# A change to a kernel

A Trainium2 kernel in raw Bass. Each change is traced through the code before it is run; then its result is given, and at the end why.

## The inputs

From the reference program:

~~~python
kernel_name = 'mk_flamingo_gated_d2_seqx_r4_b286a4'
~~~

The reference program's inputs, by name, type and shape:

~~~text
x: float32 [4, 1024, 256]
ctx_1024: float32 [4, 77, 256]
mask_BxS_ff1: float32 [4, 1024]
mask_BxS2_ik0: int32 [4, 77]
g_xattn: float32 [2]
g_ffn: float32 [2]
L0_xattn_Ws: float32 [256, 256]
L0_xattn_W: float32 [256, 256]
L0_xattn_w: float32 [256, 1]
L0_xattn_b: float32 [1, 256]
L0_xattn_Wcw: float32 [1, 256]
L0_xattn_bcw: float32 [1]
L0_xattn_Wcb: float32 [1, 256]
L0_xattn_bcb: float32 [1]
L0_ffn_W: float32 [256, 256]
L0_ffn_b: float32 [256]
L0_ffn_lora_down: float32 [4, 100]
L0_ffn_lora_up: float32 [50, 4]
L0_ffn_down_aux: float32 [100, 256]
L0_ffn_up_aux: float32 [256, 50]
L1_xattn_Wq: float32 [256, 256]
L1_xattn_bq: float32 [256]
L1_xattn_Wk: float32 [256, 256]
L1_xattn_bk: float32 [256]
L1_xattn_Wv: float32 [256, 256]
L1_xattn_bv: float32 [256]
L1_xattn_Wo: float32 [256, 256]
L1_xattn_bo: float32 [256]
L1_ffn_router_w: float32 [16, 256]
L1_ffn_bias: float32 [16]
L1_ffn_gate_w: float32 [16, 256, 256]
L1_ffn_up_w: float32 [16, 256, 256]
L1_ffn_down_w: float32 [16, 256, 256]
L1_ffn_sh_gate_w: float32 [256, 512]
L1_ffn_sh_up_w: float32 [256, 512]
L1_ffn_sh_down_w: float32 [512, 256]
~~~

## The kernel

This version passes the check below. Parts that the changes do not touch are left out, as marked.

~~~python
from contextlib import ExitStack
from dataclasses import dataclass
import numpy as np
import concourse.bass as bass
from concourse import mybir
F32 = mybir.dt.float32
F16 = mybir.dt.float16
I32 = mybir.dt.int32
ALU = mybir.AluOpType
ACT = mybir.ActivationFunctionType
AX = mybir.AxisListType.X
P = 128
D = 256
KC = D // P
B, S, TXT = 4, 1024, 77
TOK = 512
NT = TOK // P
STEPS = B * S // TOK
HALVES = S // TOK
HEADS, DH = 16, 16
HC = P // DH
PAIRS = HC * TXT
PH = PAIRS // 2
PCH = -(-PAIRS // P)
ROWS = [min(P, PAIRS - P * k) for k in range(PCH)]
GRP = -(-TXT // 4)
SL = 4 * GRP
E, NG, EPG, TOPG, TOPK = 16, 4, 4, 2, 4
EX = E + 2
NEG = -1e30
SCALE = 2.5
EPS = 1e-5
HRING = 3
SETS = 2 * GRP
SLOTS = 3 * EX
SOFT, FILM, KV, KVN, X1, LN2, LN2T, LIN, LN3, LN3T, QPROJ, PEAK, PEAKT, SCORES, PV, OT, WO, LN4, LN4T, ROUTE = (
    1, 4, 6, 5, 8, 9, 12, 14, 15, 18, 20, 22, 30, (31, 36), (35, 41), 42, 44, 45, 48, 50)
PEAK_SLOTS = [PEAK + u for u in range(NT * KC)]
SCORE_SLOTS = [first + k // 2 for first in SCORES for k in range(PCH)]
ROUTE_SLOTS = [ROUTE, ROUTE + 2, ROUTE + 3]
CHOOSE = 3
NORM1, NORM1T, FEAT, COPY = 0, 3, 5, 6
PRELUDE = [48, 49, 51, 53, 53]
PRELUDE0 = [42, 43, 45, 47, 53]
PHASES = [NORM1, NORM1 + 1, NORM1T, FEAT, COPY]
BUSY = (LN2T, LN3T, QPROJ, SCORES[0], SCORES[0] + 1, SCORES[0] + 2, SCORES[1], SCORES[1] + 1, OT, LN4T, PRELUDE[2])
# ... lines 47 to 50 left out
    def __init__(self, t):
        self.t, self.half = t, t % HALVES
    def at(self, per, k):
        return self.t * per + k
    def batch_at(self, per, k):
        return self.t // HALVES * per + k
    def batch(self):
        return self.t // HALVES
GROUPS = STEPS // 2
CHUNKS = 2 * NT
BLOCKS = 48
NPAIR = BLOCKS // 2
ROWS_G = BLOCKS * P
WORDS = NPAIR
PLACE = 4
XS = 47
SCATTER = 5
XGRING = 3
COMB = 5
LAST = STEPS + 2
FINAL = 12
SILU, PROD, HIGH, LOW, DOWN, ADD, KEEP, STORE = 1, 2, 4, 5, 8, 9, 11, 12
BEHIND = 2
ADD_LAG = 9
ROWS_RING = 8
# ... lines 76 to 94 left out
    def routed(s, u, g):
        p = nxt[g]
        nxt[g] += 1
        units.append(Unit(len(units), s * SLOTS + 3 * u, True, g=g, pair=p, r=g * NPAIR + p))
# ... lines 99 to 134 left out
UNITS = plan()
START = {v.at: v for v in UNITS}
OF_R = {v.r: v for v in UNITS if v.routed}
OF_S = {(v.tile, v.e, v.f): v for v in UNITS if not v.routed}
ENTRIES = [(v, b) for v in UNITS for b in range(len(v.entries))]
def began(T, lag):
    return START.get(T - lag)
def hid_free(v):
    return v.y_ps[1] if v.y_ps else UNITS[v.n + 1].y_ps[1]
def entry_free(n):
    v, b = ENTRIES[n]
    return v.y_ps[b] if v.routed else v.y_ps[1]
def group_stored(g):
    return [max(v.stored for v in UNITS if v.routed and v.g <= g and v.n % 4 == n) for n in range(4)]
def tanh_slots(st):
    return TANH_SLOTS1 if st.t == 1 else TANH_SLOTS
def on_dve(last, st):
    return st.t <= last
def preludes(i, sc):
    if sc is None or sc.t == STEPS - 1:
        return []
    slots = PRELUDE if sc.t else PRELUDE0
    return [(phase, Tile(sc.t + 1)) for phase, at in zip(PHASES, slots) if at == i]
class Chain:
    def __init__(self, eng, sem):
        self.eng, self.sem, self.n = eng, sem, 0
    def link(self, ins):
        ins.then_inc(self.sem, 1)
        self.n += 1
        self.eng.wait_ge(self.sem, self.n)
def build(nc, a, out):
    ctx = ExitStack()
    with ctx:
        ctx.enter_context(nc.allow_non_contiguous_dma(reason="small vectors and matrices, once"))
        def sb(name, shape, dt=F32):
            return ctx.enter_context(nc.sbuf_tensor(name, shape, dt))
        def sem(name):
            return ctx.enter_context(nc.semaphore(name))
        gate_hi, gate_lo, up_hi, up_lo = (sb(n, [P, EX, KC, D], F16) for n in
                                          ("gate_hi", "gate_lo", "up_hi", "up_lo"))
        down_dram = nc.dram_tensor("down_split", [EX, P, 2 * KC * D], F16, kind="Internal").ap()
        xs_dram = [nc.dram_tensor(f"xs_rows{n}", [ROWS_G, 2 * D], F16, kind="Internal").ap() for n in range(2)]
        y_dram = [nc.dram_tensor(f"y_rows{n}", [ROWS_G, D], F32, kind="Internal").ap() for n in range(GROUPS)]
        x_part = nc.dram_tensor("x_part", [STEPS, P, NT * D], F32, kind="Internal").ap()
        down = sb("down", [P, 4, 2, KC, D], F16)
        w_dram = nc.dram_tensor("w_split", [4, P, 2 * KC * D], F16, kind="Internal").ap()
# ... lines 181 to 216 left out
        peak = sb("peak", [P, NT, 32])
        peakT = sb("peakT", [P, TOK], F16)
        inv = sb("inv", [P, KC, NT, HC])
        smax, sden, snum = sb("smax", [P, NT]), sb("sden", [P, NT]), sb("snum", [P, 2, NT])
# ... lines 221 to 230 left out
        before = sb("before", [P, P], F16)
# ... lines 232 to 288 left out
        RING = len(stage)
        wq_tmp, wo_tmp = (t[:, :, :].rearrange("p k t -> p (k t)").rearrange("p (h k d) -> p h k d", h=2, k=KC) for t in (qT_hi, qT_lo))
        psF = ctx.enter_context(nc.psum_tensor("psF", [P, 3, 512], F32))
        psE = ctx.enter_context(nc.psum_tensor("psE", [P, 3, 512], F32))
        psY = ctx.enter_context(nc.psum_tensor("psY", [P, 2, 512], F32))
        RHO = 2
        consts = sem("consts")
        x_loaded = [sem("x_loaded0"), sem("x_loaded1")]
        xscan_loaded = sem("xscan_loaded")
# ... lines 298 to 305 left out
        slots_ready, ids_ready, scattered = sem("slots_ready"), sem("ids_ready"), sem("scattered")
        zero_filled = sem("zero_filled")
        xg_loaded = [sem(f"xg_loaded{n}") for n in range(XGRING)]
        y_stored = [sem(f"y_stored{n}") for n in range(4)]
# ... lines 310 to 351 left out
        def w256(w):
            return w.rearrange("(k p) n -> p k n", p=P)
        def expert(e, what):
            if e < E:
                return w256(a[f"L1_ffn_{what}_w"][e])
            s = e - E
            if what == "down":
                return w256(a["L1_ffn_sh_down_w"][s * D:(s + 1) * D, :])
            return w256(a[f"L1_ffn_sh_{what}_w"][:, s * D:(s + 1) * D])
        staged = [(e, what) for e in range(EX) for what in ("gate", "up", "down")]
        def run(prelude, slot):
            if prelude:
                for phase in PHASES:
                    prelude(phase, Tile(0))
            for s in range(LAST + 1):
                for i in range(SLOTS):
                    slot(i, s, Tile(s) if s < STEPS else None, Tile(s - 1) if 0 < s <= STEPS else None)
            for i in range(FINAL):
                slot(i, LAST + 1, None, None)
        def place_due(i, s):
            g = (s - 3) // 2
            return g if i == PLACE and s % 2 and 0 <= g < GROUPS else None
        def chunk_due(i, s, lag):
            g, c = (s - 6) // 2, (i - lag) // COMB
            due = s % 2 == 0 and 0 <= g < GROUPS - 1 and i >= lag and (i - lag) % COMB == 0 and c < CHUNKS
            return (g, c, g * CHUNKS + c) if due else None
        def gathers_before(n):
            return TOPK * (n // ROWS_RING - 1)
        def add_lag(s):
            return COMB - 2 if s == 6 else ADD_LAG
        def kv_stage(i, sc, st):
            if st is None:
                return (sc, i - KV0) if sc and sc.t == 0 else (None, 0)
            return (st, i - KV) if st.half == 0 and st.t else (None, 0)
        def kv_parts(n):
            if n < 4:
                c, cut = n // 2, slice(n % 2 * PH, (n % 2 + 1) * PH)
                return K_lo[:, c, cut], K_hi[:, c, cut], kv32[:, n % 2, 0:PH]
            m, rows = n - 4, ROWS[n - 4]
            return (V_lo[0:rows, m], V_hi[0:rows, m, :, 0:P],
                    kv32[0:rows, n % 2, 0:D].rearrange("p (c d) -> p c d", c=KC))
        block = ctx.enter_context(nc.Block())
        @block.sync
        def _(sp):
            def load_x(st):
                if st.t >= 2:
                    sp.wait_ge(part_stored[st.half], st.batch_at(16, 0))
                sp.dma_start(x[:, st.half], xv[st.t]).then_inc(x_loaded[st.half], 16)
            def load_scan(st):
                if st.t:
                    sp.wait_ge(xn_scan, st.at(1, 0))
                if st.t == STEPS - 1:
                    sp.wait_ge(added, CHUNKS)
                sp.dma_start(xscan[:, :, :], xv[st.t]).then_inc(xscan_loaded, 16)
# ... lines 406 to 413 left out
                sp.dma_start(dst, w256(a[name])).then_inc(small_loaded[n], 16)
            for n, name in enumerate(("Wcw", "Wcb")):
                sp.dma_start(wc_cols[:, n, :], a[f"L0_xattn_{name}"].rearrange("o (k p) -> p (o k)", p=P)).then_inc(wc_loaded, 16)
            for n, name in enumerate(("bcw", "bcb")):
                sp.dma_start(bc_row[:, n:n + 1], a[f"L0_xattn_{name}"].partition_broadcast(P)).then_inc(wc_loaded, 16)
            sp.dma_start(mask_int, a["mask_BxS2_ik0"].partition_broadcast(P)).then_inc(wc_loaded, 16)
            sp.dma_start(up_rows, a["L0_ffn_up_aux"].rearrange("(c p) u -> p c u", p=P)).then_inc(lora_loaded, 16)
            sp.dma_start(lora_dT[0:100], a["L0_ffn_lora_down"].rearrange("r d -> d r")).then_inc(lora_loaded, 16)
            sp.dma_start(lora_uT[0:4], a["L0_ffn_lora_up"].rearrange("u r -> r u")).then_inc(lora_loaded, 16)
            sp.dma_start(down_aux[0:100], a["L0_ffn_down_aux"]).then_inc(lora_loaded, 16)
            sp.dma_start(rw_rows[0:E], a["L1_ffn_router_w"].rearrange("e (k p) -> e k p", k=KC)).then_inc(lora_loaded, 16)
            for n, name in enumerate(("g_xattn", "g_ffn")):
                sp.dma_start(gains[:, 2 * n:2 * n + 2], a[name].partition_broadcast(P)).then_inc(rows_loaded, 16)
            for dst, name in ((bq, "L1_xattn_bq"), (bk, "L1_xattn_bk")):
                sp.dma_start(dst[:, :], a[name].rearrange("(k p) -> p k", p=P)).then_inc(rows_loaded, 16)
            for dst, name in ((b1_row, "L0_ffn_b"), (bo_row, "L1_xattn_bo"), (bv_row, "L1_xattn_bv"), (rbias, "L1_ffn_bias")):
                sp.dma_start(dst[:, :], a[name].partition_broadcast(P)).then_inc(rows_loaded, 16)
            load_scan(Tile(1))
            sp.wait_ge(setup_pe, 2)
            load_x(Tile(0))
            load_x(Tile(1))
            for n in range(len(staged) + RING):
                if n >= RING:
                    sp.wait_ge(split_done, n - RING + 1)
                    e, what = staged[n - RING]
                    if what == "down":
                        sp.dma_start(down_dram[e], hid[:, e % 4].rearrange("p a t -> p (a t)")).then_inc(down_stored[e % 4], 16)
                if n == RING + 14:
                    sp.wait_ge(setup_dve, 6)
                    for m, src in enumerate((w_lin[:, :, :, :], wo_tmp, wq_tmp, w_scan[:, :, :, :])):
                        sp.dma_start(w_dram[m], src.rearrange("p h k d -> p (h k d)")).then_inc(w_stored, 16)
                if n < len(staged):
                    e, what = staged[n]
                    sp.dma_start(stage[n % RING].rearrange("p (k d) -> p k d", k=KC), expert(e, what)).then_inc(stage_loaded[n % RING], 16)
            for n in range(4):
                sp.wait_ge(down_stored[n], 16 * len(range(n, EX, 4)))
            sp.wait_ge(consts, 11)
            zeros = peakT[2 * 32:P, :].unsqueeze(1)
            for rows in xs_dram:
                sp.dma_start(rows.rearrange("(n p) c -> p n c", p=P // 2),
                             zeros.to_broadcast([P // 2, ROWS_G // (P // 2), 2 * D])).then_inc(zero_filled, 16)
            def load_w(dst, m, loaded):
                sp.dma_start(dst[:, :, :, :].rearrange("p h k d -> p (h k d)"), w_dram[m]).then_inc(loaded, 16)
            def slot(i, s, sc, st):
                T = s * SLOTS + i
                if st and i == 2:
                    if st.t == 0:
                        sp.wait_ge(w_stored, 64)
                    sp.wait_ge(feat_ps, min(s + 1, STEPS))
                    load_w(w_scan, 2, w_scan_loaded)
                    if st.t:
                        sp.wait_ge(wo_ps, st.at(2, 0))
                        load_w(w_lin, 0, w_lin_loaded)
                if st and i == 18:
                    sp.wait_ge(lin_ps, st.at(2, 2))
                    load_w(w_lin, 1, w_lin_loaded)
                if st and i == 26 and s <= STEPS - 2:
                    sp.wait_ge(q_ps, st.at(2, 2))
                    load_w(w_scan, 3, w_scan_loaded)
                v = began(T, -6)
                if v and v.routed:
                    if v.pair == 0:
                        sp.wait_ge(scattered, 16 * CHUNKS * TOPK * (v.g + 1))
                    if v.r >= XGRING:
                        sp.wait_ge(up_ps, OF_R[v.r - XGRING].n + 1)
                    sp.dma_start_transpose(xg[:, v.r % XGRING], xs_dram[v.g % 2][v.pair * 2 * P:(v.pair + 1) * 2 * P, :]).then_inc(
                        xg_loaded[v.r % XGRING], 16)
                v = began(T, 3)
                if v and v.entries:
                    if v.routed:
                        if v.pair == 0:
                            sp.wait_ge(ids_ready, v.g + 1)
                        word = sp.value_load(ids[0:1, v.g % 2, v.pair:v.pair + 1])
                    for b, n in enumerate(v.entries):
                        if n >= 4:
                            sp.wait_ge(y_ps, entry_free(n - 4))
                        dst = down[:, n % 4].rearrange("p a b c -> p (a b c)")
# ... lines 491 to 497 left out
                if v and v.routed:
                    sp.wait_ge(y_used, v.y_used[0])
                    rows = y_dram[v.g][v.pair * 2 * P:(v.pair + 1) * 2 * P, :].rearrange("(b p) d -> p b d", p=P)
                    sp.dma_start(rows, y_out[v.n % 4].rearrange("p (b d) -> p b d", b=2)).then_inc(y_stored[v.n % 4], 16)
                if sc and 1 <= sc.t < STEPS - 1 and i == (44 if sc.t == STEPS - 2 else 3):
                    load_scan(Tile(s + 1))
# ... lines 504 to 529 left out
        def _(pool):
# ... lines 531 to 533 left out
            pool.affine_select(out=ident[:, :], in_=ident[:, :], compare_op=ALU.not_equal, fill=1.0,
                               base=0, pattern=[[-1, P]], channel_multiplier=1).then_inc(consts, 1)
            cn.link(pool.memset(wslide[:, :, :], 0.0))
            pool.wait_ge(text_loaded, 64)
            for k in range(KC):
                last = pool.tensor_tensor(wslide[:, k, 31:32], wslide[:, k, 31:32], wcol[:, k:k + 1], ALU.add)
            last.then_inc(consts, 1)
            cn.link(pool.memset(head_mask[:, :, :], 1.0))
            cn.link(pool.affine_select(out=head_mask[:, :, :], in_=head_mask[:, :, :], compare_op=ALU.is_ge, fill=0.0,
                                       base=0, pattern=[[-DH, HC], [0, TXT]], channel_multiplier=1))
            pool.affine_select(out=head_mask[:, :, :], in_=head_mask[:, :, :], compare_op=ALU.is_ge, fill=0.0,
                               base=DH - 1, pattern=[[DH, HC], [0, TXT]], channel_multiplier=-1).then_inc(consts, 1)
            cn.link(pool.memset(pair_mask[:, :, :, :], 1.0))
            cn.link(pool.affine_select(out=pair_mask[:, :, :, :], in_=pair_mask[:, :, :, :], compare_op=ALU.is_ge, fill=0.0,
                                       base=0, pattern=[[P, PCH], [-TXT, HC], [0, DH]], channel_multiplier=1))
            pool.affine_select(out=pair_mask[:, :, :, :], in_=pair_mask[:, :, :, :], compare_op=ALU.is_ge, fill=0.0,
                               base=TXT - 1, pattern=[[-P, PCH], [TXT, HC], [0, DH]], channel_multiplier=-1).then_inc(consts, 1)
            cn.link(pool.memset(head_sel[:, :, :, :], 0.0))
            pool.affine_select(out=head_sel[:, :, :, :], in_=head_sel[:, :, :, :], compare_op=ALU.not_equal, fill=1.0,
                               base=0, pattern=[[-HC, KC], [-1, HC], [0, TXT]], channel_multiplier=1).then_inc(consts, 1)
            cn.link(pool.memset(lower[:, :, :], 1.0))
            pool.affine_select(out=lower[:, :, :], in_=lower[:, :, :], compare_op=ALU.is_ge, fill=0.0,
                               base=-1, pattern=[[1, E], [-1, E]], channel_multiplier=0).then_inc(consts, 1)
            last = pool.tensor_copy(V_hi[:, :, :, P:P + HC], pair_mask[:, :, :, 0].unsqueeze(2).to_broadcast([P, PCH, KC, HC]))
            last.then_inc(consts, 1)
            pool.memset(peak[:, :, :], 0.0).then_inc(consts, 1)
            pool.memset(peakT[:, :], 0.0).then_inc(consts, 1)
            cn.link(pool.memset(ones[:, :], 1.0))
            pool.affine_select(out=before[:, :], in_=ones[:, :], compare_op=ALU.is_ge, fill=0.0,
                               base=-1, pattern=[[1, P]], channel_multiplier=-1).then_inc(consts, 1)
            pool.iota(iota[:, :], [[1, BLOCKS]], base=0, channel_multiplier=0,
                      allow_small_or_imprecise_dtypes=True).then_inc(consts, 1)
            def gather(n):
                g, c = n // CHUNKS, n % CHUNKS
                if n >= 2 * ROWS_RING:
                    pool.wait_ge(added, n - ROWS_RING + 1)
                dst = rows_ring[n % ROWS_RING] if g else xscan
                for k in range(TOPK):
                    pool.indirect_dma_start(dst[:, k], None, y_dram[g],
                                            bass.IndirectOffsetOnAxis(ap=slot_i[:, g % 2, c, k:k + 1], axis=0)).then_inc(
                        rows_got[n % ROWS_RING] if g else gathered, 16)
            def slot(i, s, sc, st):
                T = s * SLOTS + i
                if 2 <= s < STEPS + 2 and i == 0:
                    ex = Tile(s - 2)
                    low = lower[:, :, :].unsqueeze(1).to_broadcast([P, NT, E, E])
                    pool.wait_ge(compared, ex.at(1, 1))
                    rk.link(pool.tensor_tensor(rank_b, rank_b, low, ALU.mult))
                    pool.tensor_tensor(rank_a, rank_a, rank_b, ALU.add).then_inc(ranked, 1)
                v = began(T, LOW)
                if v:
                    n = v.n % 4
                    pool.wait_ge(ghi_done, v.n + 1)
                    pool.tensor_tensor(hid_lo[:, n], tile[:, v.n % 2], hid_hi[:, n], ALU.subtract).then_inc(glo_done, 1)
                if st and i == XS:
                    mine = xs[:, st.half]
                    pool.wait_ge(xn_ready, st.at(3, 3))
                    if st.t >= 2:
                        pool.wait_ge(scattered, 16 * CHUNKS * TOPK * (st.t // 2))
                    pool.tensor_copy(mine[:, :, 0:D], xn[:, :, :]).then_inc(xs_hi, 1)
                    pool.wait_ge(xs_hi, st.at(1, 1))
                    pool.tensor_tensor(mine[:, :, D:2 * D], xn[:, :, :], mine[:, :, 0:D], ALU.subtract).then_inc(xs_done, 1)
                g = (s - 3) // 2
                if s % 2 and 0 <= g < GROUPS and SCATTER <= i < SCATTER + 16:
                    if i == SCATTER:
                        pool.wait_ge(xs_done, 2 * g + 2)
                        pool.wait_ge(slots_ready, g + 1)
                        if g < 2:
                            pool.wait_ge(zero_filled, 32)
                        else:
                            for v in [OF_R[(g - 1) * NPAIR - 1 - m] for m in range(XGRING)]:
                                pool.wait_ge(xg_loaded[v.r % XGRING], 16 * (v.r // XGRING + 1))
                    for n in range(2 * (i - SCATTER), 2 * (i - SCATTER) + 2):
                        c, k = n // TOPK, n % TOPK
                        pool.indirect_dma_start(xs_dram[g % 2], bass.IndirectOffsetOnAxis(ap=slot_i[:, g % 2, c, k:k + 1], axis=0),
                                                xs[:, c // NT, c % NT], None).then_inc(scattered, 16)
                due = chunk_due(i, s, 0)
                if due:
                    g, c, n = due
                    if c == 0:
                        for m, count in enumerate(group_stored(g)):
                            pool.wait_ge(y_stored[m], count)
                        if s < STEPS:
                            pool.wait_ge(xn_scan, s + 1)
                        else:
                            pool.wait_ge(rho_part, STEPS * SETS)
                    if g == 0 and n:
                        pool.wait_ge(added, n)
                    gather(n)
                kst, k0 = kv_stage(i, sc, st)
                if kst and 0 <= k0 < KVN:
                    for n in range(2 * k0, min(2 * (k0 + 1), 9)):
                        pool.wait_ge(kv_hi, kst.batch_at(9, n + 1))
                        lo, hi, src = kv_parts(n)
                        pool.tensor_tensor(lo, src, hi, ALU.subtract).then_inc(kv_lo, 1)
                if st is None:
                    return
                for m in range(2 * PCH):
                    if i == SCORE_SLOTS[m] + 1:
                        k, rows = m % PCH, ROWS[m % PCH]
                        pool.wait_ge(p_hi_ready, st.at(2 * PCH, m + 1))
                        pool.tensor_tensor(p_lo[0:rows, k], p32[0:rows, m % 2], p_hi[0:rows, k], ALU.subtract).then_inc(p_lo_ready, 1)
            run(None, slot)
            for m, count in enumerate(group_stored(GROUPS - 1)):
                pool.wait_ge(y_stored[m], count)
            for c in range(CHUNKS):
                gather((GROUPS - 1) * CHUNKS + c)
        @block.tensor
        def _(pe):
            def product(out_, terms):
                for n, (lh, ll, rh, rl) in enumerate(terms):
                    pe.matmul(out_, lh, rh, start=n == 0, stop=False)
                    pe.matmul(out_, lh, rl, start=False, stop=False)
                    last = pe.matmul(out_, ll, rh, start=False, stop=n == len(terms) - 1)
                return last
            def turn(out_, in_, rows=P):
                return pe.transpose(out_, in_, ident[0:rows, 0:rows])
            pe.wait_ge(consts, 1)
            pe.wait_ge(text_loaded, 64)
            for b in range(B):
# ... lines 654 to 656 left out
            def setup(part):
# ... lines 658 to 664 left out
                if part == 1:
                    pe.wait_ge(wc_loaded, 80)
                    for n in range(2):
                        for k in range(KC):
                            last = pe.matmul(psE[:, n, 0:B * TXT], wc_cols[:, n, k:k + 1].to_broadcast([P, P]), ctxT[:, k, :],
                                             start=k == 0, stop=k == KC - 1)
                    last.then_inc(setup_pe, 1)
# ... lines 672 to 693 left out
            def routed_product(out_, w_hi, w_lo, e, f, v, b):
                mine = slice(b * P, (b + 1) * P)
                n = v.r % XGRING
                return product(out_, [(w_hi[:, bass.ds(e, 1), k, f * P:(f + 1) * P].rearrange("p o d -> p (o d)"),
                                       w_lo[:, bass.ds(e, 1), k, f * P:(f + 1) * P].rearrange("p o d -> p (o d)"),
                                       xg[:, n, k, mine], xg[:, n, KC + k, mine]) for k in range(KC)])
            def gate_up(v, bank, w_hi, w_lo):
                if v.routed:
                    for b in range(2):
                        for f in range(2):
                            cols = slice((2 * b + f) * P, (2 * b + f + 1) * P)
                            last = routed_product(psE[:, bank, cols], w_hi, w_lo, owners[v.n][b], f, v, b)
                    return last
                return product(psE[:, bank], [(w_hi[:, v.e, k, v.f * P:(v.f + 1) * P], w_lo[:, v.e, k, v.f * P:(v.f + 1) * P],
                                               eT_hi[:, k], eT_lo[:, k]) for k in range(KC)])
            def addresses(v):
                if v.pair == 0:
                    pe.wait_ge(ids_ready, v.g + 1)
                word = pe.value_load(ids[0:1, v.g % 2, v.pair:v.pair + 1])
                owners[v.n] = [pe.snap((word >> (4 * b)) & 15, min_val=0, max_val=E - 1) for b in range(2)]
                for e in owners[v.n]:
                    for c in range(2 * KC):
                        pe.lower_val((e * (KC * D) + c * P) * 2)
            def gate(v):
                if v.n == 0:
                    pe.wait_ge(split_done, len(staged))
                if v.n >= 2:
                    pe.wait_ge(g_done, v.n - 1)
                if v.routed:
                    pe.wait_ge(xg_loaded[v.r % XGRING], 16 * (v.r // XGRING + 1))
                else:
                    pe.wait_ge(lo_ready, Tile(v.tile).at(8, 8))
                gate_up(v, 2 * v.n % 3, gate_hi, gate_lo).then_inc(gate_ps, 1)
            def up(v):
                if v.n >= 1:
                    pe.wait_ge(silu_done, v.n)
                gate_up(v, (2 * v.n + 1) % 3, up_hi, up_lo).then_inc(up_ps, 1)
                owners.pop(v.n, None)
# ... lines 732 to 751 left out
            def positions():
                chosen = sel[:, :, :].rearrange("p c e -> p (c e)")
                width = CHUNKS * E
                pe.matmul(psF[:, 1, 0:width], before[:, :], chosen, start=True, stop=False)
                for c in range(1, CHUNKS):
                    pe.matmul(psF[:, 1, c * E:width], ones[:, :], chosen[:, 0:width - c * E], start=False, stop=c == CHUNKS - 1)
                for c in range(CHUNKS):
                    last = pe.matmul(psF[:, 1, width:width + E], ones[:, :], sel[:, c], start=c == 0, stop=c == CHUNKS - 1)
                return last
            def transpose_x(done):
                for c in range(KC):
                    for t in range(NT):
                        last = turn(psF[:, c, t * P:(t + 1) * P], xn[:, t, c * P:(c + 1) * P])
                    last.then_inc(done, 1)
            def rho_set(st, g, c):
                js = range(min(4, TXT - 4 * g))
                pe.wait_ge(h_ready, st.at(2 * TXT, 8 * g + (c + 1) * len(js)))
                for j in js:
                    last = pe.matmul(psF[32 * j:32 * j + 32, RHO, :], wslide[:, c, 31 - g:63 - g],
                                     tanh_tiles[:, st.at(SETS, 2 * g + c) % HRING, j],
                                     start=g == 0 and c == 0, stop=c == 1 and 4 * (g + 1) + j >= TXT)
                last.then_inc(rho_part, 1)
# ... lines 774 to 795 left out
            def scan(i, st):
                for s in range(SETS):
                    if i == tanh_slots(st)[s] + BEHIND:
                        if s == 0:
                            if st.t == 0:
                                pe.wait_ge(consts, 2)
                            else:
                                pe.wait_ge(rhoT_ready, st.at(1, 0))
                        rho_set(st, s // 2, s % 2)
            def slot(i, s, sc, st):
                T = s * SLOTS + i
# ... lines 807 to 830 left out
                if kst and 0 <= k0 < KVN:
# ... lines 832 to 840 left out
                    for n in range(2 * k0, min(2 * (k0 + 1), 9)):
# ... lines 842 to 848 left out
                        else:
                            m = n - 4
                            rows = ROWS[m]
                            last = product(psF[0:rows, n % 2, 0:D], [(flat_hi[:, k, m * P:m * P + rows],
                                                                      flat_lo[:, k, m * P:m * P + rows],
                                                                      Wvh[:, k, :], Wvl[:, k, :]) for k in range(KC)])
                        last.then_inc(kv_ps, 1)
# ... lines 856 to 910 left out
                for m in range(2 * PCH):
                    if i == SCORE_SLOTS[m]:
                        c, k, rows = m // PCH, m % PCH, ROWS[m % PCH]
                        if m == 0:
                            pe.wait_ge(peakT_ready, st.at(1, 1))
                        elif k == 0:
                            pe.wait_ge(o_ready, st.at(2, 1))
                        elif k >= 2:
                            pe.wait_ge(p_ready, st.at(2 * PCH, m - 1))
                        dst = psF[0:rows, k % 2]
                        cut = slice(k * P, k * P + rows)
                        pe.matmul(dst, K_hi[:, c, cut], qT_hi[:, c], start=True, stop=False)
                        pe.matmul(dst, K_hi[:, c, cut], qT_lo[:, c], start=False, stop=False)
                        pe.matmul(dst, K_lo[:, c, cut], qT_hi[:, c], start=False, stop=False)
                        pe.matmul(dst, head_sel[:, c].rearrange("p h t -> p (h t)")[:, cut], peakT[:, :],
                                  start=False, stop=True).then_inc(sc_ps, 1)
                if i in PV:
                    c = PV.index(i)
                    pe.wait_ge(p_lo_ready, st.at(2 * PCH, PCH * (c + 1)))
                    for t in range(NT):
                        cut, col = slice(t * P, (t + 1) * P), t % 2 * (P + HC)
                        for k in range(PCH):
                            rows = ROWS[k]
                            pe.matmul(psF[:, t // 2, col:col + P + HC], p_hi[0:rows, k, cut], V_hi[0:rows, k, c],
                                      start=k == 0, stop=False)
                            pe.matmul(psF[:, t // 2, col:col + P], p_hi[0:rows, k, cut], V_lo[0:rows, k, c],
                                      start=False, stop=False)
                            last = pe.matmul(psF[:, t // 2, col:col + P + HC], p_lo[0:rows, k, cut], V_hi[0:rows, k, c],
                                             start=False, stop=k == PCH - 1)
                    last.then_inc(pv_ps, 1)
# ... lines 941 to 957 left out
                    for t in range(NT):
                        last = product(psF[:, 0, t * E:(t + 1) * E],
                                       [(eT_hi[:, k, t * P:(t + 1) * P], eT_lo[:, k, t * P:(t + 1) * P],
                                         RWh[:, k, :], RWl[:, k, :]) for k in range(KC)])
                    last.then_inc(logit_ps, 1)
            run(prelude, slot)
        @block.scalar
        def _(act):
            def high_half(dst, ready, per, n, st, done, last=0):
                if on_dve(last, st):
                    return
                for c in range(KC):
                    act.wait_ge(ready, st.at(per, 2 * n + c + 1))
                    act.copy(dst[:, c], psF[:, c]).then_inc(done, 1)
            def prelude(j, st):
                if j == NORM1T:
                    high_half(xT_hi, xT_scan, 2, 0, st, hi_scan, last=2)
            def scan(i, st):
                for s in range(SETS):
                    if i == tanh_slots(st)[s]:
                        g, c = s // 2, s % 2
                        if s == 0:
                            act.wait_ge(feat_ready, st.at(1, 1))
                            if st.t == 0:
                                act.wait_ge(rows_loaded, 128)
                                act.activation(gains[:, :], gains[:, :], ACT.Tanh).then_inc(setup_act, 1)
                        js = range(min(4, TXT - 4 * g))
                        n = st.at(SETS, s)
                        if n >= HRING:
                            act.wait_ge(rho_part, n - HRING + 1)
                        for j in js:
                            col = st.batch() * TXT + 4 * g + j
                            act.activation(tanh_tiles[:, n % HRING, j], feat[:, c], ACT.Tanh,
                                           bias=text_bias[:, c, col:col + 1]).then_inc(h_ready, 1)
            def slot(i, s, sc, st):
                T = s * SLOTS + i
                if sc:
                    scan(i, sc)
                v = began(T, HIGH)
                if v:
                    n = v.n % 4
                    act.wait_ge(g_done, v.n + 1)
                    if v.n >= 4:
                        old = UNITS[v.n - 4]
                        if old.routed:
                            act.wait_ge(y_stored[n], old.stored)
                        else:
                            act.wait_ge(y_ps, hid_free(old))
                    else:
                        act.wait_ge(down_stored[n], 16 * len(range(n, EX, 4)))
                    act.copy(hid_hi[:, n], tile[:, v.n % 2]).then_inc(ghi_done, 1)
                v = began(T, SILU)
                if v:
                    act.wait_ge(gate_ps, v.n + 1)
                    if v.n >= 2:
                        act.wait_ge(glo_done, v.n - 1)
                    else:
                        act.wait_ge(split_done, len(staged))
                    act.activation(tile[:, v.n % 2], psE[:, 2 * v.n % 3], ACT.Silu).then_inc(silu_done, 1)
                for phase, nx in preludes(i, sc):
                    prelude(phase, nx)
                if st is None:
                    return
                if i == SOFT + 1:
                    act.wait_ge(sm_sub, st.at(1, 1))
                    act.activation(sm[:, 2], sm[:, 1], ACT.Exp).then_inc(sm_exp, 1)
                if i == FILM:
                    act.wait_ge(film_in, st.at(1, 1))
                    for n in range(2):
                        last = act.activation(film[:, n], film[:, n], ACT.Tanh, bias=bc_row[:, n:n + 1])
                    last.then_inc(film_ready, 1)
                if i == LN2T:
                    high_half(xT_hi, xT_ps, 8, 0, st, hi_ready)
# ... lines 1031 to 1036 left out
                if i == PEAKT:
                    act.wait_ge(peakT_ps, st.at(1, 1))
                    act.mul(peakT[0:32, :], psF[0:32, 0], -1.0).then_inc(peakT_ready, 1)
                for m in range(2 * PCH):
                    if i == SCORE_SLOTS[m]:
                        k, rows = m % PCH, ROWS[m % PCH]
                        act.wait_ge(sc_ps, st.at(2 * PCH, m + 1))
                        if m >= 2:
                            act.wait_ge(p_lo_ready, st.at(2 * PCH, m - 1))
                        act.activation(p32[0:rows, m % 2], psF[0:rows, k % 2], ACT.Exp).then_inc(p_ready, 1)
                if i == OT:
                    high_half(xT_hi, xT_ps, 8, 2, st, hi_ready)
# ... lines 1049 to 1058 left out
        def _(dve):
# ... lines 1060 to 1066 left out
            def split(ch, hi, lo, src):
                ch.link(dve.tensor_copy(hi, src))
                return dve.tensor_tensor(lo, src, hi, ALU.subtract)
# ... lines 1070 to 1072 left out
            def by_slot(dst, src, op):
                whole = TXT // 4
                d = dst.rearrange("p (j i) -> p i j", j=4)
                op(d[:, 0:whole, :], src[:, 0:4 * whole].rearrange("p (i j) -> p i j", j=4))
                su.link(op(d[:, whole, 0:TXT - 4 * whole], src[:, 4 * whole:TXT]))
            def setup(part):
# ... lines 1079 to 1112 left out
                if part == 5:
# ... lines 1114 to 1120 left out
                    su.link(dve.tensor_scalar(sh_scale[:, :], gains[:, 3:4], 1.0, None, ALU.mult))
                    dve.wait_ge(consts, 11)
            def split_expert(n):
                e, what = staged[n]
                dve.wait_ge(stage_loaded[n % RING], 16 * (n // RING + 1))
                if what == "down":
                    if e >= 4:
                        dve.wait_ge(down_stored[e % 4], 16 * (e // 4))
                    hi, lo, src = hid_hi[:, e % 4], hid_lo[:, e % 4], stage[n % RING]
                else:
                    hi, lo = (gate_hi, gate_lo) if what == "gate" else (up_hi, up_lo)
                    hi, lo, src = hi[:, e], lo[:, e], stage[n % RING].rearrange("p (k d) -> p k d", k=KC)
                split(su, hi, lo, src).then_inc(split_done, 1)
# ... lines 1134 to 1146 left out
            def inverse_root(ch, rstd):
                ch.link(dve.tensor_scalar(rstd.bitcast(I32), veps[:, :].bitcast(I32), -0.5, 1597463007.0,
                                          ALU.mult, ALU.add))
                for _ in range(3):
                    ch.link(dve.tensor_tensor(nwt[:, :], rstd, rstd, ALU.mult))
                    ch.link(dve.scalar_tensor_tensor(out=nwt[:, :], in0=nwt[:, :], scalar=-0.5, in1=veps[:, :],
                                                     op0=ALU.mult, op1=ALU.mult))
                    ch.link(dve.scalar_tensor_tensor(out=rstd, in0=nwt[:, :], scalar=1.5, in1=rstd,
                                                     op0=ALU.add, op1=ALU.mult))
            def normalise(ch, src, norm, done):
                inverse_root(ch, norm[:, 1])
                for t in range(NT):
                    last = dve.tensor_scalar(xn[:, t, :], src[:, t, :], norm[:, 0, t:t + 1], norm[:, 1, t:t + 1],
                                             ALU.subtract, ALU.mult)
                last.then_inc(done, 1)
            def low_half(hi, lo, ready, per, n, st, done, turned=xT_ps, last=0):
                for c in range(KC):
                    if on_dve(last, st):
                        dve.wait_ge(turned, st.at(per, 2 * n + c + 1))
                        dve.tensor_copy(hi[:, c], psF[:, c]).then_inc(ready, 1)
                    dve.wait_ge(ready, st.at(per, 2 * n + c + 1))
                    dve.tensor_tensor(lo[:, c], psF[:, c], hi[:, c], ALU.subtract).then_inc(done, 1)
            def compare(v, n, a_, b_):
                mine = v.unsqueeze(3).to_broadcast([P, NT, n, n])
                theirs = v.unsqueeze(2).to_broadcast([P, NT, n, n])
                dve.tensor_tensor(a_, theirs, mine, ALU.is_gt)
                return dve.tensor_tensor(b_, theirs, mine, ALU.is_equal)
            def break_ties(ch, n, b_):
                low = lower[:, 0:n, 0:n].unsqueeze(1).to_broadcast([P, NT, n, n])
                ch.link(dve.tensor_tensor(b_, b_, low, ALU.mult))
            def count(ch, dst, a_, b_):
                ch.link(dve.tensor_tensor(a_, a_, b_, ALU.add))
                ch.link(dve.tensor_reduce(dst, a_, AX, ALU.add))
            def route(part, st):
                score, biased = rs[:, 1], rs[:, 2]
                by = biased.rearrange("p t (g n) -> p t g n", g=NG)
                if part == 0:
                    dve.wait_ge(score_ready, st.at(1, 1))
                    fr.link(dve.tensor_scalar(score, rs[:, 0], 0.5, 0.5, ALU.mult, ALU.add))
                    fr.link(dve.tensor_tensor(biased, score, rbias[:, :].unsqueeze(1).to_broadcast([P, NT, E]), ALU.add))
                    group_scores(by)
                if part == 1:
                    mask_groups(by)
                if part == 2:
                    compare(rs[:, 6], E, rank_a, rank_b).then_inc(compared, 1)
            def group_scores(by):
                q4 = [rs[:, 3, :, 4 * n:4 * n + 4] for n in range(4)]
                dve.tensor_tensor(q4[0], by[:, :, :, 0], by[:, :, :, 1], ALU.max)
                dve.tensor_tensor(q4[1], by[:, :, :, 0], by[:, :, :, 1], ALU.min)
                dve.tensor_tensor(q4[2], by[:, :, :, 2], by[:, :, :, 3], ALU.max)
                fr.link(dve.tensor_tensor(q4[3], by[:, :, :, 2], by[:, :, :, 3], ALU.min))
                top, mid, rest_, second = [rs[:, 4, :, 4 * n:4 * n + 4] for n in range(4)]
                dve.tensor_tensor(top, q4[0], q4[2], ALU.max)
                dve.tensor_tensor(mid, q4[0], q4[2], ALU.min)
                fr.link(dve.tensor_tensor(rest_, q4[1], q4[3], ALU.max))
                fr.link(dve.tensor_tensor(second, mid, rest_, ALU.max))
                fr.link(dve.tensor_tensor(rs[:, 5, :, 0:4], top, second, ALU.add))
            def mask_groups(by):
                gscore, grank, chosen, off = [rs[:, 5, :, 4 * n:4 * n + 4] for n in range(4)]
                a4, b4 = (work[:, n:n + NT * NG * NG].rearrange("p (t e f) -> p t e f", t=NT, e=NG) for n in (0, 1024))
                fr.link(compare(gscore, NG, a4, b4))
                break_ties(fr, NG, b4)
                count(fr, grank, a4, b4)
                fr.link(dve.tensor_scalar(chosen, grank, float(TOPG), None, ALU.is_lt))
                fr.link(dve.tensor_scalar(off, chosen, 1.0, None, ALU.subtract))
                masked = rs[:, 6].rearrange("p t (g n) -> p t g n", g=NG)
                fr.link(dve.tensor_tensor(masked, by, chosen.unsqueeze(3).to_broadcast([P, NT, NG, EPG]), ALU.mult))
                fr.link(dve.tensor_tensor(masked, masked, off.unsqueeze(3).to_broadcast([P, NT, NG, EPG]), ALU.add))
            def choose(st):
                score = rs[:, 1]
# ... lines 1217 to 1225 left out
                rc.link(dve.tensor_scalar(scale, scale, SCALE, gains[:, 3:4], ALU.mult, ALU.mult))
                rc.link(dve.tensor_tensor(gw[:, mine], rs[:, 9], scale.unsqueeze(2).to_broadcast([P, NT, E]), ALU.mult))
            def place(g):
                n = g % 2
# ... lines 1230 to 1232 left out
                pl.link(dve.tensor_scalar(share, psF[:, 1, cols:cols + E], 1.0 / P, None, ALU.mult))
                pl.link(dve.tensor_tensor(over, share.unsqueeze(2).to_broadcast([P, E, 8]),
                                          iota[:, 0:8].unsqueeze(1).to_broadcast([P, E, 8]), ALU.is_gt))
                pl.link(dve.tensor_reduce(nblk, over, AX, ALU.add))
                pl.link(dve.tensor_tensor(lows, lower[:, :, :], nblk.unsqueeze(1).to_broadcast([P, E, E]), ALU.mult))
                pl.link(dve.tensor_reduce(first, lows, AX, ALU.add))
                pl.link(dve.tensor_tensor(past, first, nblk, ALU.add))
                dve.scalar_tensor_tensor(out=dest, in0=first.unsqueeze(1).to_broadcast([P, CHUNKS, E]), scalar=float(P),
                                         in1=psF[:, 1, 0:cols].rearrange("p (c e) -> p c e", c=CHUNKS),
                                         op0=ALU.mult, op1=ALU.add).then_inc(pos_read, 1)
                pl.link(dve.tensor_tensor(fill, iota[0:1, :].unsqueeze(2).to_broadcast([1, BLOCKS, E]),
                                          past[0:1].unsqueeze(1).to_broadcast([1, BLOCKS, E]), ALU.is_ge))
                pl.link(dve.tensor_reduce(owner, fill, AX, ALU.add))
# ... lines 1246 to 1265 left out
            def add_shared(v, b):
                dve.wait_ge(y_ps, v.y_ps[b])
                if v.e > E:
                    dve.wait_ge(y_used, OF_S[v.tile, E, 1].y_used[b])
                xt = x[:, v.tile % 2, 2 * b:2 * b + 2].rearrange("p t d -> p (t d)")
                dve.scalar_tensor_tensor(out=xt, in0=psY[:, (v.bank + b) % 2], scalar=sh_scale[:, 0:1], in1=xt,
                                         op0=ALU.mult, op1=ALU.add).then_inc(y_used, 1)
            def keep_rows(v):
                dve.wait_ge(y_ps, v.y_ps[1])
                dve.tensor_copy(y_out[v.n % 4], psY[:, v.bank % 2]).then_inc(y_used, 1)
            def add_rows(dst, rows, g, c):
                for k in range(TOPK):
                    last = dve.scalar_tensor_tensor(out=dst, in0=rows[:, k], scalar=wk[:, g % 2, c, k:k + 1], in1=dst,
                                                    op0=ALU.mult, op1=ALU.add)
                    if k < TOPK - 1:
                        ad.link(last)
                return last
# ... lines 1283 to 1301 left out
            def scan(i, st):
                if st.t == 0:
                    if i in (0, 3, 6, 10):
                        setup((0, 3, 6, 10).index(i) + 2)
                    for n in range(len(staged) * i // (SLOTS - 3), min(len(staged) * (i + 1) // (SLOTS - 3), len(staged))):
                        split_expert(n)
            def slot(i, s, sc, st):
                T = s * SLOTS + i
# ... lines 1310 to 1451 left out
                for m in range(2 * PCH):
                    if i == SCORE_SLOTS[m] + 1:
                        k, rows = m % PCH, ROWS[m % PCH]
                        dve.wait_ge(p_ready, st.at(2 * PCH, m + 1))
                        dve.tensor_copy(p_hi[0:rows, k], p32[0:rows, m % 2]).then_inc(p_hi_ready, 1)
                if i in PV:
                    c = PV.index(i)
# ... lines 1459 to 1477 left out
INPUTS = ["x", "ctx_1024", "mask_BxS2_ik0", "g_xattn", "g_ffn",
# ... lines 1479 to 1484 left out
def kernel(**inputs):
# ... lines 1486 to 1489 left out
    for name in INPUTS:
        v = np.ascontiguousarray(inputs[name])
        arrays[f"in_{name}"] = v
        args[name] = nc.dram_tensor(f"in_{name}", v.shape, mybir.dt.from_np(v.dtype), kind="ExternalInput").ap()
    out = nc.dram_tensor("out_x", (B, S, D), F32, kind="ExternalOutput").ap()
# ... lines 1495 to 1498 left out
~~~

## The check

Each version is built for the chip and then run in the instruction-level simulator with its race detector on. The run must end, and the outputs must be finite and agree with the reference within bounds. A version can fail by a data race, a semaphore race, a deadlock, NaN or inf, wrong values, a read of memory that it has not written, or a refusal by the build. The simulator fills memory that was never written with NaN and refuses most reads of bytes that still belong to an earlier tile. The race detector takes semaphore waits and drains, with what follows from them, as order. Queue order serves between TensorE's matmuls and transposes, except in the row-tile case below; on another engine it does not order a compute instruction's write after an earlier compute instruction's read, whatever the distance. It also counts as data races, when nothing orders them, two engines on one PSUM bank and 32-partition quadrant, reads included; two matmuls from different row tiles of one tiling mode into one bank and quadrant; and two Pool instructions in which different Q7 cores both read or both write the same 16 partitions, the cores being counted from each operand's start partition. A wait on an engine's compute instruction covers its earlier compute instructions. Most reads of SBUF or PSUM bytes last written under another tensor's name are refused, padding included.

## Change 1, to the kernel above

~~~diff
--- before.py
+++ after.py
@@ -449,9 +449,6 @@
                 sp.wait_ge(down_stored[n], 16 * len(range(n, EX, 4)))
             sp.wait_ge(consts, 11)
             zeros = peakT[2 * 32:P, :].unsqueeze(1)
-            for rows in xs_dram:
-                sp.dma_start(rows.rearrange("(n p) c -> p n c", p=P // 2),
-                             zeros.to_broadcast([P // 2, ROWS_G // (P // 2), 2 * D])).then_inc(zero_filled, 16)
             def load_w(dst, m, loaded):
                 sp.dma_start(dst[:, :, :, :].rearrange("p h k d -> p (h k d)"), w_dram[m]).then_inc(loaded, 16)
             def slot(i, s, sc, st):
@@ -598,9 +595,7 @@
                     if i == SCATTER:
                         pool.wait_ge(xs_done, 2 * g + 2)
                         pool.wait_ge(slots_ready, g + 1)
-                        if g < 2:
-                            pool.wait_ge(zero_filled, 32)
-                        else:
+                        if g >= 2:
                             for v in [OF_R[(g - 1) * NPAIR - 1 - m] for m in range(XGRING)]:
                                 pool.wait_ge(xg_loaded[v.r % XGRING], 16 * (v.r // XGRING + 1))
                     for n in range(2 * (i - SCATTER), 2 * (i - SCATTER) + 2):
~~~

### Trace

1. The diff, hunk by hunk.
 - Hunk 1 (sync): the loop over `xs_dram` goes. It held two DMAs, each reading `peakT[64:128]` and writing all of `xs_rows0` or `xs_rows1`, with `zero_filled` += 16 each.
 - Hunk 2 (pool): the wait `zero_filled >= 32` for g < 2 goes. For g >= 2 the `xg_loaded` waits stay.

2. Semaphore left behind. `zero_filled` had two increments of 16 and one waiting place, which asked for 32. Both sides are removed, so no printed wait is stranded. The name is still allocated and `zeros` is still computed; neither emits a transfer. `sp.wait_ge(consts, 11)` and the `down_stored` waits remain on sync. No deadlock comes from this.

3. Does removal of the pool wait unorder the scatters? For g = 0 and g = 1 the scatters go to `xs_dram[0]` and `xs_dram[1]` for the first time. Their only earlier access was the fill, which is gone. Their sources are covered by `xs_done >= 2*g + 2` and their indices by `slots_ready >= g + 1`. For g = 2 the buffer is number 0 again, and the waits on the last XGRING = 3 transposes of group 0 sit in the `if g >= 2` branch, as before. No new race on those rows is seen.

4. `peakT`. Hunk 1 removed a reader of partitions 64 to 127. The printed ScalarE writer is `act.mul(peakT[0:32, :], ...)`, on other partitions. The pool memset still initialises the whole tensor before `head_sel` matmuls use it, through `consts`. Nothing opens there.

5. Who writes `xs_dram` now? Sizes: BLOCKS = 48, P = 128, so ROWS_G = 6144 rows of 2*D = 512 fp16. The printed writer that is left is
 `pool.indirect_dma_start(xs_dram[g % 2], ... slot_i[:, g % 2, c, k:k + 1] ..., xs[:, c // NT, c % NT], None)`.
 For i = 5 the values n = 0, 1 give c = 0, k = 0, 1. For i = 12, n = 14, 15 give c = 3, k = 2, 3. For i = 20, n = 30, 31 give c = 7, k = 2, 3. That is 32 DMAs of 128 rows, so 4096 rows at most, and `scattered` rises by 32*16 = 512 per group.

6. Who reads it? `sp.dma_start_transpose(xg[:, v.r % XGRING], xs_dram[v.g % 2][v.pair * 2 * P:(v.pair + 1) * 2 * P, :])`. Each group has NPAIR = 24 pairs: pair 0 reads rows 0 to 255, pair 12 rows 3072 to 3327, pair 23 rows 5888 to 6143. Together that is all 6144 rows. Pair 0 waits `scattered >= 16*8*4*1 = 512`, exactly the 32 scatters, so the order is sound but the contents are not complete.

7. Can the inputs make the written rows cover the read rows? 6144 - 4096 = 2048 rows per group have no writer, whatever the routing. In `place`, each expert starts on a block boundary (`first` times `float(P)`), so the gaps are the tails of partly filled blocks plus blocks after the last expert. The transposes are static, with no skip on the number of used blocks. Groups 0 and 1 are the first users of the two buffers, so at least 2048 rows of each are read unwritten.

8. Would the gap rows spoil the output? In `routed_product` the `xg` columns are the moving operand, so each token row has its own output column. The gather uses `slot_i`, which names the scattered rows only. The lines of the down product are left out. On the printed lines the junk probably stays in rows of `y_dram` that nobody gathers. That does not help: the transpose itself reads never-written DRAM.

9. Weighing. The races and the semaphores close. The read of unwritten rows is certain on every schedule, first met in group 0's transposes, before any matmul meets the NaNs. The forecast is an uninitialised read; NaN on the way is the nearest alternative naming of the same fault, and wrong finite values are unlikely.

Verdict before the run: it reads memory that it has not written, or goes out of bounds (chance of passing: 5 in 100).

### Result

The version produced NaN or inf.

~~~text
NonfiniteError: xs_rows0 has 70656 nan elements, 53.90625%
~~~

## Why change 1 failed

Another version passed the same check. Against the failing version:

~~~diff
--- before.py
+++ after.py
@@ -447,8 +447,6 @@
                     sp.dma_start(stage[n % RING].rearrange("p (k d) -> p k d", k=KC), expert(e, what)).then_inc(stage_loaded[n % RING], 16)
             for n in range(4):
                 sp.wait_ge(down_stored[n], 16 * len(range(n, EX, 4)))
-            sp.wait_ge(consts, 11)
-            zeros = peakT[2 * 32:P, :].unsqueeze(1)
             def load_w(dst, m, loaded):
                 sp.dma_start(dst[:, :, :, :].rearrange("p h k d -> p (h k d)"), w_dram[m]).then_inc(loaded, 16)
             def slot(i, s, sc, st):
@@ -595,7 +593,9 @@
                     if i == SCATTER:
                         pool.wait_ge(xs_done, 2 * g + 2)
                         pool.wait_ge(slots_ready, g + 1)
-                        if g >= 2:
+                        if g < 2:
+                            pool.wait_ge(zero_filled, 32)
+                        else:
                             for v in [OF_R[(g - 1) * NPAIR - 1 - m] for m in range(XGRING)]:
                                 pool.wait_ge(xg_loaded[v.r % XGRING], 16 * (v.r // XGRING + 1))
                     for n in range(2 * (i - SCATTER), 2 * (i - SCATTER) + 2):
@@ -986,6 +986,11 @@
                                            bias=text_bias[:, c, col:col + 1]).then_inc(h_ready, 1)
             def slot(i, s, sc, st):
                 T = s * SLOTS + i
+                if s == 1 and i in (0, 24):
+                    act.wait_ge(consts, 11)
+                    zeros = peakT[2 * 32:P, :].unsqueeze(1)
+                    act.dma_start(xs_dram[i // 24].rearrange("(n p) c -> p n c", p=P // 2),
+                                  zeros.to_broadcast([P // 2, ROWS_G // (P // 2), 2 * D])).then_inc(zero_filled, 16)
                 if sc:
                     scan(i, sc)
                 v = began(T, HIGH)
~~~

Change 1 removed the only writer of the gap rows of `xs_dram`. Group 0's scatters write at most 32 * 128 = 4096 of the 6144 rows of `xs_rows0`. The `dma_start_transpose` loads still read all of them, 24 pairs of 256 rows. The only printed wait in front of them on the filling of those rows is pair 0's wait for `scattered`, which says nothing about rows no scatter names.

The message fits one such read: 70656 / 0.5390625 = 131072 = 256 * 512 elements, and 70656 / 512 = 138 rows never written, 118 written. Likely this is an early pair of group 0; the pair is not named.

The deciding rule comes from the check: unwritten memory holds NaN, and the message shows it refused as non-finite.

In the repair, ScalarE issues both fills at `s == 1`, `i` 0 and 24, and Pool again waits `zero_filled >= 32` before the first scatters at s = 3. The rows then really hold zeros, and the fill cannot overwrite scattered rows: a cure.

On a chip (not run) the gap rows would hold old DRAM bytes. Gate and up keep each row in its own moving column and `slot_i` gathers only placed rows, so the output may survive. The down product is left out, so harm is unclear.

The trace in hindsight. The cause forecast was right, but the outcome was named as a read of unwritten memory, while the check reported NaN. Steps 5 to 7 decided it: 4096 rows written at most, 6144 read, at least 2048 without a writer.

Step 9, "NaN on the way is the nearest alternative naming", had the reported kind in second place; the message names NaN in `xs_rows0` itself. Its "before any matmul meets the NaNs" fits the message, which names the DRAM source.

Step 8 rested on the left-out down product and said "probably"; the result does not settle whether junk rows reach the output. Steps 2 to 4 named no second fault.

To carry over. When a fill of a scatter buffer is removed or moved, count the rows the scatters can write against the rows the later static loads read, since the scatters write only the rows they name. If the remainder has no writer, the simulator's NaN fill surfaces at the load, even where the output would never use those rows.
